# A change to a kernel

A Trainium2 kernel in raw Bass. Each change is traced through the code before it is run; then its result is given, and at the end why.

## The inputs

From the reference program:

~~~python
kernel_name = 'mk_conv_attn_hybrid_d2_conv_nchw96_f8f633'
~~~

The reference program's inputs, by name, type and shape:

~~~text
x: float32 [8, 96, 64, 64]
L0_conv_ln1_g: float32 [96]
L0_conv_ln1_b: float32 [96]
L0_conv_skip_scale: float32 [96]
L0_conv_ln2_g: float32 [96]
L0_conv_ln2_b: float32 [96]
L0_conv_skip_scale2: float32 [96]
L0_conv_in_proj_w: float32 [384, 96]
L0_conv_conv2d_w: float32 [192, 1, 3, 3]
L0_conv_conv2d_b: float32 [192]
L0_conv_x_proj_w: float32 [4, 38, 192]
L0_conv_dt_projs_w: float32 [4, 192, 6]
L0_conv_dt_projs_b: float32 [4, 192]
L0_conv_A_logs: float32 [768, 16]
L0_conv_Ds: float32 [768]
L0_conv_out_norm_g: float32 [192]
L0_conv_out_norm_b: float32 [192]
L0_conv_out_proj_w: float32 [96, 192]
L0_conv_cab_w1: float32 [32, 96, 3, 3]
L0_conv_cab_b1: float32 [32]
L0_conv_cab_w2: float32 [96, 32, 3, 3]
L0_conv_cab_b2: float32 [96]
L0_conv_ca_w1: float32 [3, 96, 1, 1]
L0_conv_ca_b1: float32 [3]
L0_conv_ca_w2: float32 [96, 3, 1, 1]
L0_conv_ca_b2: float32 [96]
L1_attn_Wqkv: float32 [96, 288]
L1_attn_bqkv: float32 [288]
L1_attn_Wff: float32 [96, 96]
L1_attn_bff: float32 [96]
L1_ffn_W1: float32 [384, 96]
L1_ffn_b1: float32 [384]
L1_ffn_W2: float32 [96, 384]
L1_ffn_b2: float32 [96]
~~~

## The kernel

This version passes the check below. Parts that the changes do not touch are left out, as marked.

~~~python
import concourse.bass as bass
import numpy as np
from concourse import mybir
from contextlib import ExitStack
from itertools import accumulate
F32 = mybir.dt.float32
BF16 = mybir.dt.bfloat16
F16 = mybir.dt.float16
F8 = mybir.dt.float8e5
ALU = mybir.AluOpType
ACT = mybir.ActivationFunctionType
AX_X = mybir.AxisListType.X
NB, C, H, W = 8, 96, 64, 64
L = H * W
DI = 2 * C
DA = 128
DR = DI - DA
NS = 16
RANK = 6
XR3 = 3 * (RANK + 2 * NS)
NDIR = 4
# ... lines 22 to 24 left out
GROUPS = 32
HEADS = 6
HD = C // HEADS
HID = 4 * C
MT = HID // 128
SQ3 = 3
EPS = 1e-5
CH = 512
NCH = L // CH
RPC = CH // W
SC = 1024
NSC = L // SC
PAD = W + 2
PE_TAPS = 5
HH = H // 2
POOL_ROWS = HH // 4
OWN_ROWS = HH // 4
SLOTS = 2
CREDIT = 4
RING = 7
# ... lines 45 to 51 stand in the diff
TURNS = ((slice(1, 16, 4), slice(6, 16, 8)),) * 2 + ((slice(1, 16, 4),),)
TURN_AT = ({1: (14, 15), 5: (0, 1), 6: (2, 4), 9: (6, 7), 13: (8, 9), 14: (10, 11)},) * 2 + \
    ({1: (13, 14), 5: (15, 1), 9: (4, 6), 13: (8, 10)},)
BLOCKS = 8
TRING = 2
PRE_AT, SOFTPLUS_AT, DU_AT, DELTA_AT = 2, 3, 5, 7
BT_AT, BT_OUT_AT, DUT_AT, DUT_OUT_AT = 8, 9, 11, 12
Y_AT, Y_ADD_AT = 5, 7
TAIL = 3
CAB1_AT, SUM_AT, CAB2_AT, CA_AT, X2_AT = 9, 13, 19, 23, 26
FIRST = 2
STORES = 4
LN_EXP_SET, SOFTPLUS_SET = 6, 24
def column_map():
    at, cols = 0, {}
    for name, shape in (
        ("conv_b", (2,)), ("conv_wr", (9,)), ("dt_b", (6,)), ("ln1", (2,)), ("on", (2, 2)),
        ("w_out", (2, C)), ("skip", (1,)), ("ln2", (2,)), ("cab1_b", (1,)), ("cab2_b", (1,)), ("skip2", (1,)), ("ca1", (SQ3,)), ("ca1_b", (1,)),
        ("ca2", (C,)), ("ca2_b", (1,)), ("wq_t", (C + 1,)), ("w_kv", (2 * C,)), ("w_ff", (C,)),
        ("bff_row", (C,)), ("b1", (MT,)), ("b2", (1,)),
        ("ident", (128,)), ("ones_c", (C,)), ("ones_di", (128,)), ("block3", (C,)), ("groups", (GROUPS,)),
# ... lines 73 to 78 left out
    at, cols = 0, {}
# ... lines 80 to 84 left out
    at, cols = 0, {}
# ... lines 86 to 89 left out
def build(nc, x, weights, phase_weights, setup_weights, out, gate_dram, gn_dram):
    xp_dram = nc.dram_tensor("xp", (128, 5 * 128), F32, kind="Internal").ap()
    bc_dram = nc.dram_tensor("bc", (2, 2, NDIR // 2, NS, L), F32, kind="Internal").ap()
# ... lines 93 to 102 left out
    wt = put("wt", [128, n_cols], F32)
# ... lines 104 to 127 left out
    def col(name, p=128, i=None):
        first, shape = cols[name]
        ap = wt[0:p, first:first + int(np.prod(shape))]
        if len(shape) == 2:
            ap = ap.rearrange("p (a b) -> p a b", a=shape[0])
        if len(shape) == 3:
            ap = ap.rearrange("p (a b c) -> p a b c", a=shape[0], b=shape[1])
        return ap if i is None else ap[:, i:i + 1]
# ... lines 136 to 162 left out
    rest = at("rest", [PIECE, SLOTS, CH], F32, C0 + 512)
# ... lines 164 to 167 left out
    conv_acc = at("conv_acc", [128, SC], F32, 5 * KB16)
    conv_tap = at("conv_tap", [128, 2, CH], F32, 5 * KB16 + SC * 4)
# ... lines 170 to 179 left out
    KB4 = SC * 4
    scan_place = iter(range(B0, B0 + 64 * KB4, KB4))
    def scan_buf(name, ring=None):
        first = [next(scan_place) for _ in range(ring or 1)][0]
        return at(name, [128, SC] if ring is None else [128, ring, SC], F32, first)
    delta, du, decay, state, c_sb = (scan_buf(n, r) for n, r in (
        ("delta", 2), ("du", 2), ("decay", 2), ("state", RING), ("c_sb", CRING)))
    b_sb, dbu = map(scan_buf, ("b_sb", "dbu"))
# ... lines 188 to 217 left out
    KB1 = CH * 2
    h16 = at("h16", [128, 2, MT, CH], F16, B0)
    h16b = at("h16b", [128, 2, MT, CH], F16, B0 + 6 * KB1)
    h8 = at("h8", [128, 2, MT, CH], F8, B0 + 12 * KB1)
    y16 = at("y16", [C, 2, CH], F16, B0 + 15 * KB1)
    y16b = at("y16b", [C, 2, CH], F16, B0 + 17 * KB1)
    q1 = at("q1", [C, 2, CH], F8, B0 + 19 * KB1)
# ... lines 225 to 228 left out
    with ExitStack() as ctx:
        ps2 = [ctx.enter_context(nc.psum_tensor(f"ps{i}", [128, SC], F32)) for i in range(4)]
        ps = [[t[:, s * CH:(s + 1) * CH] for s in range(SLOTS)] for t in ps2]
# ... lines 232 to 234 left out
        ur_in ur_cols_in xp_mm xp_hi xp_out xp_rest xp_mid xp_low parts_zero bc_stored parts_in pre_mm delta_made delta_ready du_ready b_mm decayed dbu_ready
        dbu_pooled scanned carried weighted tail_weighted summed y_taken c_in_0 c_in_1 c_in_2 c_in_3 b_in_0
# ... lines 237 to 246 left out
        S = {n: ctx.enter_context(nc.semaphore(n)) for n in names}
# ... lines 248 to 319 left out
        with nc.Block() as block:
            @block.sync
            def _(sp):
                sp.dma_start(wt[:, :], weights).then_inc(S["w_loaded"], 16)
# ... lines 324 to 333 left out
            def _(act):
# ... lines 335 to 340 left out
            def _(dve):
# ... lines 342 to 349 left out
                low, up = col("ident")[:, 0:DR], col("ident")[:, DR:128]
                nc.vector.tensor_tensor(fold_w[:, 0:DR], low, up, ALU.add)
                nc.vector.tensor_tensor(fold_w[:, DR:128], low, up, ALU.add)
                for half in range(2):
                    nc.vector.tensor_copy(sel[:, :, half * 128:half * 128 + 128],
                                          scol(setup, "sel", XR3)[:, half, :].unsqueeze(2).broadcast_to([XR3, NS, 128]))
# ... lines 356 to 365 left out
                for i in range(2):
                    nc.vector.tensor_scalar(d_diag[:, i, :], col("ident"), d_sum[:, i:i + 1], None, ALU.mult)
# ... lines 368 to 378 left out
                for g in range(2):
                    for order in range(2):
                        places = ((w3, order, order, 0, 128), (w3, 2 + order, 2, DR * order, DR * order + DR))
                        other_half = (w3_up, 4, 2, DR, 128) if order == 0 else (w3_up, 3, 2, 0, DR)
                        for from_, i, src, lo_p, hi_p in places + (other_half,):
                            for to, st, first, count in ((NS * g, 2 * g, 3 * NS * order, NS),
                                                         (C_ROW + NS * g, 2 * g + 1, 3 * NS * order, NS),
                                                         (DT0 + RANK * g, 2 * g + order, 6 * NS, RANK)):
                                last = nc.vector.tensor_copy(w_xp[lo_p:hi_p, i, to:to + count],
                                                             from_[lo_p:hi_p, st, src, first:first + count])
                last.then_inc(S["setup_dve"], 1)
            @block.tensor
            def _(pe):
                pe.wait_ge(S["w_loaded"], 80 + 16 * GROUPS)
                group_mean(pe)
                group_var(pe)
            @block.gpsimd
            def _(pool):
                pool.memset(w_xp[:, :, :], 0.0).then_inc(S["setup_pool"], 1)
        with nc.Block() as block:
            @block.sync
            def _(sp):
                for n in ("tok_parts", "tok_dve", "tok_mean_mm", "tok_var_mm", "tok_act"):
                    sp.sem_clear(S[n])
                sp.sem_inc(S["stored"], 16 * (STORES - 1))
                sp.sem_inc(S["last_stored"], 16)
        def sl(j):
            return slice(j * CH, (j + 1) * CH)
        def rows(j, by=0):
            return slice(j * RPC + by, j * RPC + by + RPC)
        def rc(ap):
            return ap.rearrange("p (r w) -> p r w", w=W)
        def staggered(*stages):
            for t in range(NCH + max(lag for lag, _ in stages)):
# ... lines 413 to 418 stand in the diff
        def ln_sum(pe, j, src, ready, bank, freed, done):
            pe.wait_ge(ready, j + 1)
            wait_free(pe, freed, j)
            pe.matmul(bank[0:C, :], col("ones_c", C), src[0:C, sl(j)], start=True, stop=True).then_inc(done, 1)
        def ln_center(dve, j, src, bank, mean_mm, cen, centered):
            dve.wait_ge(mean_mm, j + 1)
            dve.tensor_tensor(cen[:, sl(j)], src[0:C, sl(j)], bank[0:C, :], ALU.subtract).then_inc(centered, 1)
        def ln_square(act, j, cen, centered, sq, squared):
            act.wait_ge(centered, j + 1)
            act.activation(sq[:, sl(j)], cen[:, sl(j)], ACT.Square).then_inc(squared, 1)
        def ln_root(act, j, bank, var_mm, root, logged, done, p=C):
            act.wait_ge(var_mm, j + 1)
            act.activation(root[:, sl(j)], bank[0:p, :], ACT.Ln, bias=col("eps", p)).then_inc(logged, 1)
            act.wait_ge(logged, j + 1)
            act.activation(root[:, sl(j)], root[:, sl(j)], ACT.Exp, scale=-0.5).then_inc(done, 1)
        def ln_unit(dve, j, cen, root, rooted, unit, done):
            dve.wait_ge(rooted, j + 1)
            dve.tensor_tensor(unit[0:C, sl(j)], cen[:, sl(j)], root[:, sl(j)], ALU.mult).then_inc(done, 1)
        def prep_a(img):
            bank = dict(zip(("turn0", "turn1", "unit0", "unit1", "za", "halo", "xi", "mix"), sum(ps, [])))
            with nc.Block() as block:
                @block.sync
                def _(sp):
                    for to, from_, count in ((0, 0, 128 + DR), (128 + DR, 384, DR), (128 + 2 * DR, 128, DR),
                                             (128 + 3 * DR, 256, 128)):
                        sp.dma_start(w_in_sb[:, to:to + count], phase_weights[:, from_:from_ + count])\
# ... lines 445 to 449 left out
                def _(pool):
                    pool.memset(pad_a[:, :, :], 0.0).then_inc(S["pads_zero"], 1)
                    pool.memset(pad_r[:, :, :], 0.0).then_inc(S["pads_zero"], 1)
                    for t in range(PE_TAPS):
                        pool.tensor_tensor(conv_diag[:, t, :], col("ident"), conv_w[:, t:t + 1].broadcast_to([128, 128]),
                                           ALU.mult)
                @block.scalar
                def _(act):
# ... lines 458 to 468 left out
                    def z_out(j):
                        act.wait_ge(S["za_mm"], j + 1)
                        act.copy(gate_a[:, sl(j)], bank["za"]).then_inc(S["za_out"], 1)
                        act.wait_ge(S["mix_mm"], j + 1)
                        p = slice(DR, 128) if j < NCH // 2 else slice(0, DR)
                        act.copy(gate_r[p, sl(j % (NCH // 2))], bank["mix"][p, :]).then_inc(S["zr_out"], 1)
                    staggered((1, unit), (3, affine), (5, z_out))
                @block.vector
                def _(dve):
                    def normalise(j):
                        four = lambda ap: ap.rearrange("p (g t) -> p g t", g=4)
                        scale = tok["scale"][0:C, 4 * j:4 * j + 4].unsqueeze(2).broadcast_to([C, 4, 128])
                        shift = tok["shift"][0:C, 4 * j:4 * j + 4].unsqueeze(2).broadcast_to([C, 4, 128])
# ... lines 482 to 506 left out
                def _(pe):
                    w_in = w_in_sb[0:C, :]
                    def turn(j):
                        wait_free(pe, S["gn_scaled"], j, 2)
                        for q in range(4):
                            mm = pe.transpose(bank[f"turn{j % 2}"][0:C, q * 128:(q + 1) * 128], x_tok[:, 4 * j + q, :],
                                              col("ident"))
                        mm.then_inc(S["x_turned"], 1)
                    def turn_unit(j):
                        pe.wait_ge(S["ln1_unit"], j + 1)
                        wait_free(pe, S["ln1_ready"], j, 2)
                        for q in range(4):
                            mm = pe.transpose(bank[f"unit{j % 2}"][0:C, q * 128:(q + 1) * 128], x_tok[:, 4 * j + q, :],
                                              col("ident"))
                        mm.then_inc(S["unit_turned"], 1)
                    def in_proj(j):
# ... lines 523 to 533 left out
                        if j == NCH // 2:
                            pe.matmul(bank["halo"][:, 0:W], up, cen1[:, j * CH - W:j * CH], start=True, stop=True)
                            pe.matmul(bank["halo"][:, W:2 * W], low, cen1[:, j * CH:j * CH + W], start=True, stop=True)\
# ... lines 537 to 541 left out
        def to_parts(eng, o, p, g, piece):
            return eng.dma_start(parts[(3 * o + p) * NS:(3 * o + p + 1) * NS, 2 * g, :],
                                 piece[o][NS * g:NS * g + NS, :])
        def to_parts_dt(eng, o, p, g, piece):
            return eng.dma_start(parts[6 * NS + p * RANK:6 * NS + (p + 1) * RANK, 2 * g + o, :],
                                 piece[o][DT0 + RANK * g:DT0 + RANK * g + RANK, :])
        def to_rows(eng, o, part, kind):
            row = C_ROW * kind
            to = bc_dram[kind, o].rearrange("g n l -> (g n) l")
            if o == 0:
                return eng.dma_start(to, xf_nat[row:row + 2 * NS, :])
            return eng.dma_start(to[:, part * (L // 2):(part + 1) * (L // 2)], xf_col[part][row:row + 2 * NS, :])
# ... lines 554 to 561 left out
        def prep_b():
# ... lines 563 to 565 left out
            conv_ring = (ps2[0], ps2[1], ps2[3])
            def conv_bank(i):
                return conv_ring[i % len(conv_ring)]
            with nc.Block() as block:
                @block.sync
                def _(sp):
# ... lines 572 to 589 left out
                    for kind in range(2):
                        to_rows(sp, 0, 0, kind).then_inc(S["bc_stored"], 16)
# ... lines 592 to 599 left out
                    sp.wait_ge(S["bc_stored"], 2 * 16)
                    sp.wait_ge(S["xp_out"], 2 * NCH)
                    for kind in range(2):
                        to_rows(sp, 1, 0, kind).then_inc(S["bc_stored"], 16)
# ... lines 604 to 608 left out
                def _(pool):
                    def tap_times(t):
                        tap = pad_r[:, t // 3:t // 3 + POOL_ROWS, t % 3:t % 3 + W]
                        pool.tensor_scalar(rc(conv_tap[:, t % 2, :] if t else conv_acc[:, 0:CH]), tap,
# ... lines 613 to 615 left out
                    for t in range(1, 9):
# ... lines 617 to 621 left out
                        pool.tensor_tensor(conv_acc[:, 0:CH], conv_acc[:, 0:CH], conv_tap[:, t % 2, :], ALU.add)\
# ... lines 623 to 630 left out
                def _(pe):
                    for i in range(NCH // SLOTS):
                        wait_free(pe, S["u_ready"], i, len(conv_ring))
                        for s in range(SLOTS):
                            j = i * SLOTS + s
                            for t in range(PE_TAPS):
                                mm = pe.matmul(conv_bank(i)[:, s * CH:(s + 1) * CH], conv_diag[:, t, :],
# ... lines 638 to 673 left out
                    for q in range(2):
                        for p in range(3):
                            mm = pe.matmul(ps2[2][:, q * CH:(q + 1) * CH], dt_w[6 * NS:XR3, p, 0, :], parts[6 * NS:XR3, 0, sl(q)],
# ... lines 677 to 679 left out
                def _(act):
                    def u_out(i):
                        act.wait_ge(S["conv_taps"], (9 - PE_TAPS) * (i + 1))
                        act.activation(ua[:, i * SC:(i + 1) * SC], conv_bank(i)[:, :], ACT.Silu,
# ... lines 684 to 689 left out
                    def ur_out(src, first, count):
                        bias = col("conv_b", 128, 1)
                        act.activation(ur_rows[:, first * W:(first + count) * W], src, ACT.Silu, bias=bias)
                        turned = ur_cols[:, :, :].rearrange("p w h -> p h w")[:, first:first + count, :]
                        act.activation(turned, rc(src[0:DR, :]), ACT.Silu, bias=bias[0:DR, :])
                        here = ur[DR:128, :].rearrange("p (w h) -> p h w", h=H)[:, HH + first:HH + first + count, :]
# ... lines 696 to 701 left out
                    ur_out(ps2[2][:, :], POOL_ROWS + OWN_ROWS, HH - POOL_ROWS - OWN_ROWS).then_inc(S["ur_ready"], 1)
# ... lines 703 to 707 left out
                    ur_out(conv_acc[:, :], 0, POOL_ROWS + OWN_ROWS).then_inc(S["ur_ready"], 1)
                    u_out(2)
                    gates(NCH - 1)
                    u_out(3)
                    def take(i):
                        o, j = divmod(i, NCH)
                        if i == NCH:
                            act.wait_ge(S["gate_r_stored"], 32)
                        act.wait_ge(S["xp_mm"], i + 1)
                        bank = xp_bank(i)
                        act.copy(piece_of(hi, o, j), in_order(bank[0:PIECE, :], o)).then_inc(S["xp_hi"], 1)
                        if o == 0:
                            act.copy(xf_nat[:, sl(j)], bank[0:XROWS, :]).then_inc(S["xp_out"], 1)
                        else:
                            act.copy(turned_rows(xf_col[0][:, :], j), wh(bank[0:XROWS, 0:CH // 2]))
                            act.copy(turned_rows(xf_col[1][:, :], j), wh(bank[0:XROWS, CH // 2:CH]))\
                               .then_inc(S["xp_out"], 1)
                    for i in range(2 * NCH):
                        take(i)
                    tables(act, SOFTPLUS_SET)
# ... lines 728 to 733 stand in the diff
                    def r_tap(t, before=0):
                        if before:
                            acc, first, last = rc(conv_acc[:, CH:SC]), POOL_ROWS, POOL_ROWS + OWN_ROWS
                        else:
                            acc, first, last = rc(ps2[2][:, :]), POOL_ROWS + OWN_ROWS, HH
                        tap = pad_r[:, first + t // 3:last + t // 3, t % 3:t % 3 + W]
                        weight = col("conv_wr")[:, t:t + 1]
                        if t == 0:
                            dve.tensor_scalar(acc, tap, weight, None, ALU.mult).then_inc(S["conv_r"], 1)
                        else:
                            dve.wait_ge(S["conv_r"], before + t)
                            dve.scalar_tensor_tensor(acc, tap, weight, acc, ALU.mult, ALU.add)\
                               .then_inc(S["conv_r"], 1)
                    def a_taps(i):
                        acc = rc(conv_bank(i)[:, :])
                        for k, t in enumerate(range(PE_TAPS, 9)):
                            first = i * SLOTS * RPC + t // 3
                            tap = pad_a[:, first:first + SLOTS * RPC, t % 3:t % 3 + W]
                            if k == 0:
                                dve.wait_ge(S["conv_mm"], i + 1)
# ... lines 754 to 785 left out
        def scan():
            pb, pc, py = ps2[0:2], ps2[2], ps2[3]
            def chunk_at(T, c):
                return c if T < 3 else NSC - 1 - c
            def span(first, n):
                return slice(first, first + n)
            def chunk(t, T, at):
                if T % 3 == 1:
                    return t[:, :].rearrange("p (h w) -> p w h", w=W)[:, span(at * (SC // H), SC // H), :]
                return t[:, span(at * SC, SC)]
            def like(t, T):
                return t.rearrange("p (w h) -> p w h", h=H) if T % 3 == 1 else t
            def part_cols(at, k, q, own=slice(0, XR3)):
                return parts[own, k, span(at * SC + q * CH, CH)]
# ... lines 800 to 803 left out
            def slot(g, n):
                return (g * NS + n) % RING
            def made(g, n):
                return BY_DVE if g == 0 and n in (1, 5) else MADE[g // NSC % 3][n]
            def by_tail(g, n):
                return g == 6 * NSC - 1 and n >= NS - TAIL
            order_of = [(g, n) for g in range(6 * NSC) for n in range(NS)]
            counts = {how: list(accumulate((made(g, n) == how for g, n in order_of), initial=0))
                      for how in (BY_DVE, BY_POOL, TURNED)}
            def so_far(how, g, n):
                return counts[how][g * NS + n + 1]
            def turned_columns(T):
                return MADE[T % 3].count(TURNED) * len(orders(T))
            def turned_states(T):
                return [n for few in TURNS[T % 3] for n in range(NS)[few]]
            def orders(T):
                return (0,) if T % 3 == 0 else (1,) if T % 3 == 1 else (0, 1)
            def c_landed(T, c, n):
                before = sum(32 if t % 3 == 2 else 16 for t in range(T)) * (NSC * NS // CRING)
                return (c * (NS // CRING) + (n // CRING + 1)) * (32 if T % 3 == 2 else 16) + before
# ... lines 824 to 841 stand in the diff
                        if T == 0 and following[0] == 1:
                            sp.wait_ge(S["bc_stored"], 6 * 16)
                        for n in range(NS):
                            if g * NS + n < LATE // 2:
# ... lines 846 to 856 stand in the diff
                        else:
# ... lines 858 to 870 stand in the diff
                    pe.sem_inc(S["summed"], CREDIT)
                    def spread(T, at, bank, n):
                        first = (0, 128, 64)[T % 3]
                        own = slice(0, 3 * NS) if T == 0 else slice(0, XR3)
                        for q in range(2):
                            mm = pe.matmul(bank[:, q * CH:(q + 1) * CH], sel[own, n, first:first + 128],
                                           part_cols(at, 2 * (T // 3), q, own), start=True, stop=True)
                        return mm
                    def pre_dt(T, at):
                        ways = [(2 * (T // 3) + T % 3,) * 2] if T % 3 < 2 else \
                            [(2 * (T // 3) + h, 4 + 2 * (T // 3) + h) for h in range(2)]
                        own = slice(6 * NS, XR3) if T == 0 else slice(0, XR3)
                        for q in range(2):
                            for i, (k, w) in enumerate(ways):
                                for p in range(3):
                                    mm = pe.matmul(pc[:, q * CH:(q + 1) * CH], dt_w[own, p, w, :],
                                                   part_cols(at, k, q, own), start=(i == 0 and p == 0),
                                                   stop=(i == len(ways) - 1 and p == 2))
                        mm.then_inc(S["pre_mm"], 1)
                    def turn_b(T, at, g):
                        pe.wait_ge(S["delta_ready"], g + 1)
                        own = slice(0, 3 * NS) if T == 0 else slice(0, XR3)
                        first, count = orders(T)[0] * 128, len(orders(T))
                        for j in range(BLOCKS):
                            block_cols = parts[own, 2 * (T // 3), span(at * SC + j * 128, 128)]
                            to = 16 * j
                            for few in TURNS[T % 3]:
                                states = sel[own, few, first:first + 128 * count:128]
                                columns = len(range(NS)[few]) * count
                                out_ = pc[:, to:to + columns].rearrange("p (i o) -> p i o", o=count)
                                mm = pe.matmul(out_, block_cols, states, start=True, stop=True)
                                to += columns
                        mm.then_inc(S["bt_mm"], 1)
                    def turn_du(g):
                        pe.wait_ge(S["bt_out"], g + 1)
                        for j in range(BLOCKS):
                            mm = pe.transpose(pc[:, j * 128:(j + 1) * 128], du[:, g % 2, j * 128:(j + 1) * 128],
                                              col("ident"))
                        mm.then_inc(S["dut_mm"], 1)
                    def turn_back(g, n):
                        pe.wait_ge(S["dbut_made"], so_far(TURNED, g, n))
                        src = dbu_t[so_far(TURNED, g, n) % TRING]
                        for j in range(BLOCKS):
                            mm = pe.transpose(pb[n % 2][:, j * 128:(j + 1) * 128], src[:, j, :], col("ident"))
                        mm.then_inc(S["turned"], 1)
                    def add_up(g, n):
                        if n == 0:
                            pe.wait_ge(S["y_taken"], g + CREDIT)
                        if by_tail(g, n):
                            pe.wait_ge(S["tail_weighted"], n - NS + TAIL + 1)
                        else:
                            pe.wait_ge(S["weighted"], g * NS + n + 1 + CREDIT)
                        for q in range(2):
                            mm = pe.matmul(py[:, q * CH:(q + 1) * CH], col("ident"),
                                           state[:, slot(g, n), q * CH:(q + 1) * CH],
                                           start=(n == 0), stop=(n == NS - 1))
                        mm.then_inc(S["summed"], 1)
                    def add_y(T, at):
                        old = (ua, None, ur, ya, None, yr)[T]
                        for q in range(2):
                            o = py[:, q * CH:(q + 1) * CH]
                            if T % 3 == 1:
                                by_col = ya[:, :].rearrange("p (h w) -> p w h", w=W)[:, rows(2 * at + q), :]
                                pe.matmul(rc(o), col("ident"), by_col, start=False, stop=False)
                            else:
                                pe.matmul(o, d_diag[:, T // 2, :] if T in (0, 2) else col("ident"),
                                          old[:, sl(2 * at + q)], start=False, stop=False)
                    def steps(T, c, previous, following):
                        g = c + T * NSC
                        at = chunk_at(T, c)
                        for n in range(NS):
                            if made(g, n) != BY_POOL:
                                pe.wait_ge(S["scanned"], g * NS + n - 1 + CREDIT)
                                if made(g, n) == TURNED:
# ... lines 945 to 949 left out
                            for m in SUMS_AT[n]:
                                if n >= OWN_FROM:
                                    add_up(g, m)
                                elif previous:
# ... lines 954 to 958 left out
                            if n == PRE_AT and following:
                                next_at = chunk_at(*following)
# ... lines 961 to 964 left out
                                pre_dt(following[0], next_at)
                            if n == BT_AT and following:
                                turn_b(following[0], chunk_at(*following), g + 1)
                            if n == DUT_AT and following:
# ... lines 969 to 973 left out
                def _(act):
                    for q in ("carried", "y_taken"):
                        act.sem_inc(S[q], CREDIT)
                    def take_y(T, at, g):
                        if g == 0:
                            act.wait_ge(S["parts_in"], 24 * 16)
                            act.wait_ge(S["bc_stored"], 6 * 16)
                        act.wait_ge(S["summed"], (g + 1) * NS + CREDIT)
                        if T == 5:
                            act.copy(y5[0:DR, span(at * SC, SC)], py[0:DR, :])
                            by_row = y5[DR:128, :].rearrange("p (h w) -> p h w", w=W)
                            last = act.copy(by_row[:, :, span(at * (SC // H), SC // H)],
                                            py[DR:128, :].rearrange("p (w h) -> p h w", h=H))
                        else:
                            last = act.copy(chunk(yr if T == 2 else ya, T, at), like(py[:, :], T))
                        last.then_inc(S["y_taken"], 1)
                    def carry_on(T, g, n):
                        last = SC - 1 if T < 3 else 0
                        act.wait_ge(S["scanned"], g * NS + n + 1 + CREDIT)
                        act.copy(carry[:, n:n + 1], state[:, slot(g, n), last:last + 1]).then_inc(S["carried"], 1)
                    def softplus(T, g):
                        tables(act, SOFTPLUS_SET)
                        act.wait_ge(S["pre_mm"], g + 1)
                        act.activation(pc[:, :], pc[:, :], ACT.Softplus, bias=col("dt_b", 128, T))\
                           .then_inc(S["delta_made"], 1)
                        ln_exp_tables(act)
                    def delta_out(g):
                        act.wait_ge(S["du_ready"], g + 1)
                        act.wait_ge(S["decayed"], max(g - 1, 0) * NS)
                        act.copy(delta[:, g % 2, :], pc[:, :]).then_inc(S["delta_ready"], 1)
                    def b_out(T, g):
                        count = turned_columns(T)
                        act.wait_ge(S["bt_mm"], g + 1)
                        act.copy(b_t[:, g % 2, :, 0:count],
                                 pc[:, 0:16 * BLOCKS].rearrange("p (j i) -> p j i", i=16)[:, :, 0:count])\
                           .then_inc(S["bt_out"], 1)
                    def du_out(g):
                        act.wait_ge(S["dut_mm"], g + 1)
                        if g > 0:
                            act.wait_ge(S["dbut_made"], so_far(TURNED, g - 1, NS - 1))
                        act.copy(du_t[:, :, :], pc[:, :].rearrange("p (j d) -> p j d", d=128))\
                           .then_inc(S["dut_out"], 1)
                    def times_b(T, g, n, half):
                        turn = so_far(TURNED, g, n)
                        if half == 0:
                            act.wait_ge(S["bt_out"], g + 1)
                            act.wait_ge(S["dut_out"], g + 1)
                            if turn > TRING:
                                act.wait_ge(S["turned"], turn - TRING)
                        count = len(orders(T))
                        wide = 128 // count
                        for j in range(half * BLOCKS // 2, (half + 1) * BLOCKS // 2):
                            for o in range(count):
                                i = turned_states(T).index(n) * count + o
                                part = slice(o * wide, (o + 1) * wide)
                                last = act.activation(dbu_t[turn % TRING][:, j, part], du_t[:, j, part], ACT.Copy,
# ... lines 1030 to 1035 stand in the diff
                                if when == at_step and (when > n) == ahead and made(g, n) == TURNED:
                                    times_b(T, g, n, half)
                    def steps(T, c, previous, following):
                        g = c + T * NSC
                        for n in range(NS):
                            if n == 0:
                                act.wait_ge(S["delta_ready"], g + 1)
# ... lines 1043 to 1048 stand in the diff
                                if n == SOFTPLUS_AT:
                                    softplus(following[0], g + 1)
                                if n == DELTA_AT:
                                    delta_out(g + 1)
                                if n == BT_OUT_AT:
                                    b_out(following[0], g + 1)
                                if n == DUT_OUT_AT:
                                    du_out(g + 1)
                                turned_products(following[0], g + 1, n, True)
                            if g == 0 and n == 0:
                                b_out(0, 0)
                            if g == 0 and n == 1:
                                du_out(0)
                            turned_products(T, g, n, False)
                            if n > 0:
# ... lines 1064 to 1070 stand in the diff
                @block.vector
                def _(dve):
                    dve.sem_inc(S["scanned"], CREDIT)
                    def u_of(T, at):
                        return chunk(ur if T % 3 == 2 else ua, T, at)
                    def next_du(T, at, g):
                        dve.wait_ge(S["delta_made"], g + 1)
                        if g > 1:
                            dve.wait_ge(S["dbu_pooled"], so_far(BY_POOL, g - 2, NS - 1) + CREDIT)
                        if g > 1:
                            dve.wait_ge(S["dut_mm"], g - 1)
                        dve.tensor_tensor(like(du[:, g % 2, :], T), like(pc[:, :], T), u_of(T, at), ALU.mult)\
                           .then_inc(S["du_ready"], 1)
                    def steps(T, c, previous, following):
                        g = c + T * NSC
                        after = (following[0], chunk_at(*following)) if following else None
                        way = slice(None, None, 1 if T < 3 else -1)
                        fresh = c == 0
                        for n in range(NS):
                            if made(g, n) == BY_POOL:
                                dve.wait_ge(S["dbu_pooled"], so_far(BY_POOL, g, n) + CREDIT)
                                rate, what = pb[n % 2][:, way], dbu[:, way]
                            elif made(g, n) == TURNED:
                                dve.wait_ge(S["turned"], so_far(TURNED, g, n))
                                rate, what = decay[:, n % 2, way], pb[n % 2][:, way]
                            else:
                                dve.wait_ge(S["b_mm"], so_far(BY_DVE, g, n))
                                if n == 0:
                                    dve.wait_ge(S["du_ready"], g + 1)
                                dve.tensor_tensor(pb[n % 2][:, :], pb[n % 2][:, :], du[:, g % 2, :], ALU.mult)\
                                   .then_inc(S["dbu_ready"], 1)
                                dve.wait_ge(S["dbu_ready"], so_far(BY_DVE, g, n))
# ... lines 1103 to 1106 left out
                            if g * NS + n >= RING:
                                dve.wait_ge(S["summed"], g * NS + n - RING + 1 + CREDIT)
                            if not fresh:
                                dve.wait_ge(S["carried"], (g - 1) * NS + n + 1 + CREDIT)
# ... lines 1111 to 1113 left out
                    dve.wait_ge(S["delta_made"], 1)
                    dve.tensor_tensor(du[:, 0, :], pc[:, :], u_of(0, 0), ALU.mult).then_inc(S["du_ready"], 1)
                    each_chunk(steps)
                    for n in range(NS - TAIL, NS):
                        dve.wait_ge(S["carried"], (6 * NSC - 1) * NS + n + 1 + CREDIT)
                        dve.wait_ge(S[f"c_in_{n % CRING}"], c_landed(5, NSC - 1, n))
                        here = state[:, slot(6 * NSC - 1, n), :]
                        dve.tensor_tensor(here, here, c_sb[:, n % CRING, :], ALU.mult).then_inc(S["tail_weighted"], 1)
                @block.gpsimd
                def _(pool):
                    pool.sem_inc(S["weighted"], CREDIT)
                    pool.sem_inc(S["dbu_pooled"], CREDIT)
                    for k in (1, 3):
                        pool.memset(parts[0:6 * NS, k, :], 0.0).then_inc(S["parts_zero"], 1)
                    def times_b(g, n):
                        before = so_far(BY_POOL, g, n) - 1
                        pool.wait_ge(S["du_ready"], g + 1)
                        pool.wait_ge(S["b_in_0"], b_landed(g, n))
                        if before:
                            h, m = [x for x in order_of if made(*x) == BY_POOL][before - 1]
                            pool.wait_ge(S["scanned"], h * NS + m + 1 + CREDIT)
                        pool.tensor_tensor(dbu[:, :], b_sb[:, :], du[:, g % 2, :], ALU.mult)\
                            .then_inc(S["dbu_pooled"], 1)
                    def steps(T, c, previous, following):
                        g = c + T * NSC
                        for n in range(NS):
                            if n + POOL_AHEAD < NS and made(g, n + POOL_AHEAD) == BY_POOL:
# ... lines 1141 to 1143 left out
                            pool.wait_ge(S["carried"], g * NS + n + 1 + CREDIT)
                            pool.wait_ge(S[f"c_in_{n % CRING}"], c_landed(T, c, n))
                            pool.tensor_tensor(state[:, slot(g, n), :], state[:, slot(g, n), :], c_sb[:, n % CRING, :],
                                               ALU.mult).then_inc(S["weighted"], 1)
                    each_chunk(steps)
        def post(img, b):
# ... lines 1150 to 1154 left out
            bank.update(zip(("attn0", "t2_mean", "t2_var", "y", "h0", "h1", "h2", "attn1"), sum(ps, [])))
            with nc.Block() as block:
                @block.sync
                def _(sp):
                    for part, here in ((slice(0, FIRST * CH), "back_first"), (slice(FIRST * CH, L), "back_in")):
# ... lines 1160 to 1177 left out
                def _(pe):
# ... lines 1179 to 1282 left out
                      .then_inc(S["f_mm"], 1)
                    if b + 1 < NB:
                        group_var(pe)
                    pe.wait_ge(S["f_out"], 1)
                    def attend(j):
                        wait_free(pe, S["x3_ready"], j, 2)
                        if j == 1 and b + 1 < NB:
                            pe.wait_ge(S["tok_act"], 1)
                        pe.matmul(bank[f"attn{j % 2}"][0:C, :], f_sb[:, :], tn[:, sl(j)], start=True, stop=True)\
                          .then_inc(S["attn_mm"], 1)
                    def hidden(j):
                        pe.wait_ge(S["q1_ready"], j + 1)
                        for m in range(MT):
                            wait_free(pe, S["h_half"], j * MT + m, MT)
                            pe.matmul(bank[f"h{m}"], w1_q[:, m * 128:(m + 1) * 128], q1[:, j % 2, :],
                                      start=True, stop=True).then_inc(S["h_mm"], 1)
                    def back(j):
                        pe.wait_ge(S["h_quant"], j + 1)
                        wait_free(pe, S["y_half"], j)
                        for m in range(MT):
# ... lines 1303 to 1308 stand in the diff
                              (4, lambda j: ln_sum(pe, j, sq3, S["t2_squared"], bank["t2_var"], S["t2_log"],
                                                   S["t2_var_mm"])),
                              (6, hidden), (8, back))
                @block.scalar
                def _(act):
                    ln_exp_tables(act)
                    def yr_copy(j):
                        act.wait_ge(S["yr_mm"], j + 1)
                        act.copy(yrc[:, sl(j)], bank[f"yr{j % 2}"][0:DR, :]).then_inc(S["yr_copied"], 1)
                    def on_square(j):
                        act.wait_ge(S["on_centered"], j + 1)
                        act.activation(sqa[:, sl(j)], ya[:, sl(j)], ACT.Square)
                        act.activation(sqr[:, sl(j)], yrc[:, sl(j)], ACT.Square).then_inc(S["on_squared"], 1)
                    def ln2_affine(j):
                        act.wait_ge(S["ln2_unit"], j + 1)
                        act.activation(cpad[:, rows(j, 1), :], rc(cen2[:, sl(j)]), ACT.Identity,
                                       bias=col("ln2", C, 1), scale=col("ln2", C, 0)).then_inc(S["ln2_ready"], 1)
                    def gelu(j):
                        if j == 0:
                            act.wait_ge(S["hs_zero"], 1)
                        act.wait_ge(S["side_mm"], j + 1)
                        for i in range(3):
                            dst, src = (slice(1, W), slice(0, W - 1)) if i == 0 else \
                                (slice(0, W), slice(0, W)) if i == 1 else (slice(0, W - 1), slice(1, W))
                            last = act.activation(hs[32 * i:32 * i + 32, rows(j, 1), dst],
# ... lines 1334 to 1353 left out
                    def kv_copy(j):
                        for i in (2 * j, 2 * j + 1):
                            act.wait_ge(S["kv_mm"], i + 1)
                            act.copy(kv[:, 2 * i:2 * i + 2, :],
# ... lines 1358 to 1374 left out
                    act.copy(m_sb[:, :], bank["m"][0:C, 0:C]).then_inc(S["m_out"], 1)
                    def half(j):
                        if j >= 2:
                            act.wait_ge(S["h_biased"], j - 1)
                        for m in range(MT):
                            act.wait_ge(S["h_mm"], j * MT + m + 1)
                            act.copy(h16[:, j % 2, m, :], bank[f"h{m}"]).then_inc(S["h_half"], 1)
                    def y_half(j):
# ... lines 1383 to 1385 left out
                        act.copy(y16[:, j % 2, :], bank["y"][0:C, :]).then_inc(S["y_half"], 1)
# ... lines 1387 to 1393 left out
                def _(pool):
# ... lines 1395 to 1413 left out
                def _(dve):
# ... lines 1415 to 1446 left out
                    def sides(j):
# ... lines 1448 to 1451 left out
                        for i in range(3):
                            dst, src = (slice(1, W), slice(0, W - 1)) if i == 0 else \
                                (slice(0, W), slice(0, W)) if i == 1 else (slice(0, W - 1), slice(1, W))
                            last = dve.tensor_copy(side_rows[32 * i:32 * i + 32, :, dst],
# ... lines 1456 to 1530 left out
                    staggered((0, attended),
                              (2, lambda j: ln_center(dve, j, x3, bank["t2_mean"], S["t2_mean_mm"], cen3,
# ... lines 1533 to 1543 left out
        with nc.Block() as block:
            @block.sync
            def _(sp):
                sp.wait_ge(S["stored"], 16 * (STORES - 1))
                sp.wait_ge(S["last_stored"], 16)
def pack(inputs):
# ... lines 1550 to 1553 left out
    wt = _np.zeros((128, n), _np.float32)
    wp = _np.zeros((128, pn), _np.float32)
    ws = _np.zeros((128, sn), _np.float32)
    def put(name, value, p0=0):
        t, (first, shape) = (wt, cols[name]) if name in cols else (wp, pcols[name]) if name in pcols else \
# ... lines 1559 to 1578 left out
    for k in range(NDIR):
        half = slice(DR * (k % 2), DR * (k % 2) + DR)
        T, TR = 3 * (k // 2) + k % 2, 3 * (k // 2) + 2
        for p in range(3):
            dt0 = 6 * NS + p * RANK
            to_rows = [(k - k % 2 + i, (k % 2) * 3 * NS + p * NS, RANK + i * NS, NS) for i in range(2)]
            for st, row0, from0, count in to_rows + [(k, dt0, 0, RANK)]:
                wk = g["x_proj_w"][k, from0:from0 + count]
                wx[:, st, k % 2, row0:row0 + count] = wk[:, :DA].T
                wx[half, st, 2, row0:row0 + count] = wk[:, DA:].T
# ... lines 1589 to 1627 left out
    put("ident", eye)
# ... lines 1629 to 1643 left out
    return wt, wp, ws
def kernel(**inputs):
# ... lines 1646 to 1650 left out
    wt, wp, ws = pack(inputs)
    arrays = {"x": _np.ascontiguousarray(inputs["x"]), "weights": wt, "phase_weights": wp, "setup_weights": ws}
    aps = [nc.dram_tensor(k, a.shape, _mybir.dt.from_np(a.dtype), kind="ExternalInput").ap() for k, a in arrays.items()]
    out = nc.dram_tensor("out", (NB, C, H, W), F32, kind="ExternalOutput").ap()
    gates = nc.dram_tensor("gates", (DI, L), F32, kind="Internal").ap()
    gn = nc.dram_tensor("gn", (C, L), F32, kind="Internal").ap()
# ... lines 1657 to 1659 left out
~~~

## The check

Each version is built for the chip and then run in the instruction-level simulator with its race detector on. The run must end, and the outputs must be finite and agree with the reference within bounds. A version can fail by a data race, a semaphore race, a deadlock, NaN or inf, wrong values, a read of memory that it has not written, or a refusal by the build. The simulator fills memory that was never written with NaN and refuses most reads of bytes that still belong to an earlier tile.

## Change 1, to the kernel above

~~~diff
--- before.py
+++ after.py
@@ -45,7 +45,7 @@
 CRING = 4
 SUMS_AT = ((11,), (12,), (13,), (14,), (15,), (), (0,), (1,), (2,), (3,), (4,), (5,), (6, 7), (8,), (9,), (10,))
 OWN_FROM = 6
-B_AHEAD = 5
+B_AHEAD = 3
 POOL_AHEAD = 3
 BY_DVE, BY_POOL, TURNED = "dbt"
 MADE = ("dtdbdttbdtdbdttb", "dtdbdttbdtdbdttb", "dtdbdtdbdtdbdtdb")
@@ -413,6 +413,9 @@
                 for lag, stage in sorted(stages, key=lambda s: -s[0]):
                     if 0 <= t - lag < NCH:
                         stage(t - lag)
+        def keep_busy(pe, bank, count):
+            for _ in range(count):
+                pe.matmul(bank, col("ident"), wt[:, 0:CH], start=True, stop=True)
         def wait_free(eng, freed, j, slots=1):
             if j >= slots:
                 eng.wait_ge(freed, j - slots + 1)
@@ -728,6 +731,9 @@
                     act.wait_ge(S["pre_mm"], 1)
                     act.activation(ps2[2][:, :], ps2[2][:, :], ACT.Softplus, bias=col("dt_b", 128, 0))\
                        .then_inc(S["delta_made"], 1)
+                    act.wait_ge(S["bc_stored"], 2 * 16)
+                    act.wait_ge(S["delta_made"], 1)
+                    act.copy(delta[:, 0, :], ps2[2][:, :]).then_inc(S["delta_ready"], 1)
                     ln_exp_tables(act)
                 @block.vector
                 def _(dve):
@@ -824,18 +830,18 @@
             def b_landed(g, n):
                 return sum((32 if h // NSC % 3 == 2 else 16) for h, m in order_of[:g * NS + n + 1]
                            if made(h, m) == BY_POOL)
+            def spread_row(eng, T, at, kind, n, dst, landed):
+                if T % 3 < 2:
+                    eng.dma_start(dst, bc_dram[kind, T % 3, T // 3, n:n + 1, span(at * SC, SC)]
+                                 .broadcast_to([128, SC])).then_inc(S[landed], 16)
+                else:
+                    for h in range(2):
+                        eng.dma_start(dst[DR * h:DR * h + DR, :],
+                                     bc_dram[kind, h, T // 3, n:n + 1, span(at * SC, SC)]
+                                     .broadcast_to([DR, SC])).then_inc(S[landed], 16)
             with nc.Block() as block:
                 @block.sync
                 def _(sp):
-                    def spread_row(T, at, kind, n, dst, landed):
-                        if T % 3 < 2:
-                            sp.dma_start(dst, bc_dram[kind, T % 3, T // 3, n:n + 1, span(at * SC, SC)]
-                                         .broadcast_to([128, SC])).then_inc(S[landed], 16)
-                        else:
-                            for h in range(2):
-                                sp.dma_start(dst[DR * h:DR * h + DR, :],
-                                             bc_dram[kind, h, T // 3, n:n + 1, span(at * SC, SC)]
-                                             .broadcast_to([DR, SC])).then_inc(S[landed], 16)
                     def steps(T, c, previous, following):
                         g = c + T * NSC
                         at = chunk_at(T, c)
@@ -846,11 +852,7 @@
                                 late(2 * n)
                                 late(2 * n + 1)
                             sp.wait_ge(S["weighted"], g * NS + n - CRING + 1 + CREDIT)
-                            spread_row(T, at, 1, n, c_sb[:, n % CRING, :], f"c_in_{n % CRING}")
-                            if n + B_AHEAD < NS:
-                                spread_b(T, at, g, n + B_AHEAD)
-                            elif following:
-                                spread_b(following[0], chunk_at(*following), g + 1, n + B_AHEAD - NS)
+                            spread_row(sp, T, at, 1, n, c_sb[:, n % CRING, :], f"c_in_{n % CRING}")
                     def late(i):
                         if i < 2:
                             to_rows(sp, 1, 1, i).then_inc(S["bc_stored"], 16)
@@ -858,13 +860,8 @@
                             p = (i - 2) // 4
                             which = to_parts if i % 2 == 0 else to_parts_dt
                             which(sp, 1, p, i // 2 % 2, (hi, mid, low)[p]).then_inc(S["parts_in"], 16)
-                    def spread_b(T, at, g, n):
-                        if made(g, n) == BY_POOL:
-                            sp.wait_ge(S["dbu_pooled"], so_far(BY_POOL, g, n) - 1 + CREDIT)
-                            spread_row(T, at, 0, n, b_sb[:, :], "b_in_0")
                     sp.wait_ge(S["bc_stored"], 4 * 16)
-                    for n in range(B_AHEAD):
-                        spread_b(0, 0, 0, n)
+                    spread_row(sp, 0, 0, 0, MADE[0].index(BY_POOL), b_sb[:, :], "b_in_0")
                     each_chunk(steps)
                 @block.tensor
                 def _(pe):
@@ -1030,6 +1027,10 @@
                                                       scale=b_t[:, g % 2, j, i:i + 1])
                         if half == 1:
                             last.then_inc(S["dbut_made"], 1)
+                    def spread_b(T, at, g, n):
+                        if made(g, n) == BY_POOL and so_far(BY_POOL, g, n) > 1:
+                            act.wait_ge(S["dbu_pooled"], so_far(BY_POOL, g, n) - 1 + CREDIT)
+                            spread_row(act, T, at, 0, n, b_sb[:, :], "b_in_0")
                     def turned_products(T, g, at_step, ahead):
                         for n, halves in TURN_AT[T % 3].items():
                             for half, when in enumerate(halves):
@@ -1043,6 +1044,8 @@
                             act.wait_ge(S["scanned"], g * NS + n - 1 + CREDIT)
                             act.activation(pb[n % 2][:, :] if made(g, n) == BY_POOL else decay[:, n % 2, :], delta[:, g % 2, :],
                                            ACT.Exp, scale=a_neg[:, T, n:n + 1]).then_inc(S["decayed"], 1)
+                            if n + B_AHEAD < NS:
+                                spread_b(T, chunk_at(T, c), g, n + B_AHEAD)
                             if n == Y_AT and previous:
                                 take_y(previous[0], chunk_at(*previous), g - 1)
                             if following:
@@ -1064,7 +1067,6 @@
                                 carry_on(T, g, n - 1)
                             elif previous:
                                 carry_on(previous[0], g - 1, NS - 1)
-                    delta_out(0)
                     each_chunk(steps)
                     carry_on(5, 6 * NSC - 1, NS - 1)
                     take_y(5, 0, 6 * NSC - 1)
@@ -1303,6 +1305,8 @@
                             mm = pe.matmul(bank["y"][0:C, :], w2_q[:, m, :], h8[:, j % 2, m, :],
                                            start=(m == 0), stop=(m == MT - 1))
                         mm.then_inc(S["y_mm"], 1)
+                        if j >= NCH - 4:
+                            keep_busy(pe, bank["t2_mean"], 3 if j == NCH - 1 else 1)
                     staggered((0, attend),
                               (2, lambda j: ln_sum(pe, j, x3, S["x3_ready"], bank["t2_mean"], S["t2_centered"],
                                                    S["t2_mean_mm"])),
~~~

### Trace

1. Hunks in order.
- `B_AHEAD` goes 5 to 3.
- `keep_busy` is defined: matmuls of `col("ident")` by `wt[:, 0:CH]`, no semaphore.
- In `prep_b`, ACT waits `bc_stored` 32 and `delta_made` 1, copies `ps2[2]` to `delta[:, 0, :]` and increments `delta_ready`.
- `spread_row` leaves the sync body and takes an engine argument.
- SP steps lose `spread_b`; one SP DMA to `b_sb` for the first pool state stays.
- ACT gains `spread_b` (waits `dbu_pooled`, DMA to `b_sb`, `b_in_0`), called after the Exp.
- `delta_out(0)` is removed from the scan.
- `back(j)` calls `keep_busy` on `bank["t2_mean"]` for j >= 4.

2. Does ACT request every pool row? Both `MADE` strings carry 'b' at n = 3, 7, 11, 15. ACT issues them at n = 0, 4, 8, 12, always with n + 3 < 16. State (0,3) has `so_far` = 1, is skipped by ACT and comes from SP, where `MADE[0].index("b")` = 3. Every row is issued once.

3. Is `b_sb` overwritten early? For (0,7), `so_far` = 2, so ACT waits `dbu_pooled` >= 1 + 4 = 5, which is the first Pool product done. That product waited for `b_in_0` >= 16, so the SP DMA had landed before the ACT DMA is issued. `b_landed` adds 16 or, at T % 3 == 2, 32; at (0,7) it is 32, and `spread_row` issues two DMAs in the 32 case. Only one row is in flight, so increments from different queues do not mix.

4. Could the new ACT wait deadlock? At ACT step 8 for state 11, it needs the product of state 7. Pool issues that at its step 4, after weighting state 3, which needs `carried` for state 3, given at ACT step 4. At ACT step 4 of a later chunk, the product of 3 comes in Pool step 0, after `carried` for (g-1,15), which ACT gives at step 0. At ACT step 0 the product of (g-1,15) comes at Pool step 12, needing `carried` of 11, given at step 12. No cycle appears. At g = 0, step 4 needs only the SP row and `du_ready`.

5. Are the DRAM rows stored before ACT reads them? For T = 0 the rows are kind 0, order 0; ACT's new wait `bc_stored` >= 32 in `prep_b` covers them, since SP waits 2 * 16 before starting the next stores. For T >= 1, ACT has already passed `bc_stored` >= 96 in `take_y` at g = 1, n = 5. This is ordered.

6. `keep_busy`: `col("ident")` is [128, 128], the moving operand is [128, 512] fp32, and the output is one 2 KiB bank of 128 partitions. `wt` is zero-filled by the host and loaded, so all is finite. Does DVE still read `t2_mean`? `back(4)` is at t = 12. The last mean sum is j = 7 at t = 9. At t = 11 PE runs the variance sum j = 7, which waits `t2_squared` >= 8; ACT squares after `centered` 8, hence after DVE read the bank. PE reaches t = 12 only afterwards. Later users of the bank start with PE writes on the same queue; the Trainium skill's TensorE page states that MATMULs start and complete in program order. This closes.

7. The early copy: its source is the Softplus result, guarded by `delta_made` >= 1. That is a semaphore between two ACT instructions, which is enough for the read. The destination lies at the start of the scan area; the wait for 32 fits a release of `xf_nat`, though the address lines are left out. No failure is established there. The table set is irrelevant to a copy, and `ln_exp_tables` follows.

8. What did the removed `delta_out(0)` order? It held
`act.wait_ge(S["du_ready"], g + 1)` with g = 0, before `act.copy(delta[:, g % 2, :], pc[:, :]).then_inc(S["delta_ready"], 1)`.
So `delta_ready` >= 1 used to mean two things: the ACT copy had read `pc`, and DVE had read `pc` and written `du[:, 0, :]`. After the change `delta_ready` is 1 before the scan block begins, while DVE makes `du` only inside the scan:
`dve.tensor_tensor(du[:, 0, :], pc[:, :], u_of(0, 0), ALU.mult).then_inc(S["du_ready"], 1)`.

9. Who relied on that? `turn_b(0, ., 0)` opens with `pe.wait_ge(S["delta_ready"], g + 1)`, now met at once. It then writes `pc[:, to:to + columns]` with `to` starting at 0, 16, ..., 112: bank 0 of `ps2[2]`, the bank DVE is reading for `du`. It needs only `parts` and `sel`, ready since `prep_b`. No printed wait on `du_ready` stands on this path. The PSUM page of the Trainium skill says two engines on one bank and quadrant at once raise a collision, and that colliding reads return wrong data.

10. Does another wait close it? `turn_du(0)` waits `bt_out` >= 1. ACT gives that in `b_out(0, 0)` after `bt_mm` >= 1, at step n = 0. ACT's step 0 waits for `delta_ready` >= 1, met already, and its Exp waits `scanned` >= 3, met by the credit of 4. Neither passes through DVE's `du`. So `turn_du(0)` may also read `du[:, 0, :]` before DVE has written it. PE's own step waits are `scanned` >= 3 at n = 0 and >= 4 at n = 1, both met by the credit; only n = 2 (>= 5) implies that DVE has passed `du`.

11. Where is `turn_b` for g = 0 called? The PE lines that call it are left out. ACT runs `b_out(0, 0)` at n = 0 and `du_out(0)` at n = 1, so the turns belong early; a call before PE's n = 2 wait leaves the race open, while a call behind it or an unprinted `du_ready` wait would close it. The diff adds no such wait on PE.

12. For g >= 1 `delta_out(g + 1)` keeps its `du_ready` wait, so later chunks are unchanged.

13. Weighing: the row prefetch on ACT and the filler matmuls close. The lost `du_ready` link for chunk 0 leaves PE's write of `pc` and its read of `du` unordered against DVE on every printed path. The forecast is a data race at the start of the scan, tempered by the unprinted call site.

Verdict before the run: it fails with a data race (chance of passing: 36 in 100).

### Result

The version failed with a data race.

~~~text
PsumBankConflict: PSUM bank conflict (core 0): PE WRITE(ps2) and the earlier DVE READ(ps2) both use PSUM bank 4, partitions 0-31, and nothing orders them: the earlier instruction is DVE instruction #203 and engine PE is only synchronized with DVE instructions through #202.
Prior Instruction I-9724 : DVE TensorTensor wait:S[delta_made]>=1 out=[dt.float32@du_109_set:[[2048, 128], [1, 1024]]] in=[dt.float32@ps2_set:[[1024, 128], [1, 1024]], dt.float32@ua_89_set:[[4096, 128], [1, 1024]]] op=AluOpType.mult  update:S[du_ready]++1
Current Instruction I-2223 :  PE Matmult wait:S[delta_ready]>=1 out=[dt.float32@ps2_set:[[1024, 128], [1, 4]]] in=[dt.bfloat16@sel_52_set+256:[[4096, 48], [1024, 4]], dt.bfloat16@parts_91_set:[[16384, 48], [1, 128]]] start_tensor_calc=True stop_tensor_calc=True tile_size=(64, 128) tile_position=(0, 0) 
~~~

## Trying a fix

Steps 8 to 10 found it: I-2223 is `turn_b`'s first matmul, passed by `delta_ready` >= 1; I-9724 is DVE #203, reading `pc` (bank 4) for `du`, while PE knows DVE only through #202. PE needs `du_ready` before writing; `turn_b` also precedes `turn_du`.

~~~diff
--- before.py
+++ after.py
@@ -887,4 +887,5 @@
                     def turn_b(T, at, g):
                         pe.wait_ge(S["delta_ready"], g + 1)
+                        pe.wait_ge(S["du_ready"], g + 1)
                         own = slice(0, 3 * NS) if T == 0 else slice(0, XR3)
                         first, count = orders(T)[0] * 128, len(orders(T))
~~~

The wait puts DVE's read of `pc` and write of `du` before both PE turns of chunk 0. DVE's first product needs only `delta_made` >= 1, so no cycle arises. For later chunks `delta_ready` already implies the same count, and the next `du_ready` increment follows on DVE in order. The remaining risk is a fault that the early stop hid, in the ACT row requests or in the filler matmuls on `t2_mean`, whose other users are partly left out. Chance of passing: 84 in 100.

The patched version passed the check.

The run confirms that the wait orders PE's write of `pc` after DVE's read, and that no hidden fault stops the check; the patched version was not run on a chip. The patch cures the fault and keeps the whole change. It gives up the overlap of `turn_b` for chunk 0 with the `du` multiply, which was the hazard. The row requests, filler matmuls and early copy passed together, none tested alone.

## Why change 1 failed

The rule is that a semaphore orders only what its increment was ordered after. The Trainium skill's PSUM page makes the missing order matter: a TensorE write and a VectorE read on one bank and quadrant at once raise an error, and the reader mostly gets wrong data. Before the change, the `du_ready` wait in `delta_out(0)` protected these lines. On a chip the collision can occur whenever the two overlap; a write that lands before the read also spoils `du`. The chip case is not run.

The trace in hindsight. The forecast was right, and for the real cause. Steps 8 and 9 decided it, and both hold. Step 11 rested on left-out lines, the call site of `turn_b`; the message settles that PE makes the call for chunk 0 without having waited for the `du` multiply. Step 10's second exposure, PE reading `du[:, 0, :]` early, is not named by the message; the patched version does not have it, since `turn_du` waits `bt_out`, which follows the guarded `turn_b`. Steps 4, 6 and 7 found no failure in the row prefetch, the filler matmuls and the early `delta` copy; the patched version keeps all three, and the check accepts them.

To carry over. When a semaphore's increment moves to an earlier place, or a wait before it is removed, list every waiter on that semaphore and check which order it had inherited through the old increment.
